# A change to a kernel

A Trainium2 kernel in Tile. Each change is traced through the code before it is run; then its result is given, and at the end why.

## The inputs

From the reference program:

~~~python
kernel_name = 'mk_adaln_d1_jaxref_r4_69b49a'
~~~

The reference program's inputs, by name, type and shape:

~~~text
L0_attn_out: float32 [4, 2048, 256]
L0_attn_Ww: float32 [256, 256]
L0_attn_Wr: float32 [256, 256]
L0_attn_decay: float32 [4]
L0_attn_log_alpha: float32 [4]
L0_ffn_w1_w: float32 [1024, 256]
L0_ffn_w1_s: float32 [1024]
L0_ffn_w2_w: float32 [1024, 256]
L0_ffn_w2_s: float32 [1024]
L0_ffn_h1_w: float32 [1024, 1024]
L0_ffn_h1_s: float32 [1024]
L0_ffn_h2_w: float32 [1024, 1024]
L0_ffn_h2_s: float32 [1024]
L0_ffn_w3_w: float32 [256, 1024]
L0_ffn_w3_s: float32 [256]
L0_c: float32 [4, 256]
L0_wmod: float32 [256, 1536]
~~~

## The kernel

This version passes the check below.

~~~python
from contextlib import ExitStack
import numpy as np
import concourse.bass as bass
import concourse.tile as tile
from concourse import mybir
from concourse._compat import with_exitstack
F32 = mybir.dt.float32
FR = mybir.dt.float32r
BF = mybir.dt.bfloat16
I32 = mybir.dt.int32
AF = mybir.ActivationFunctionType
ALU = mybir.AluOpType
AX = mybir.AxisListType
PSUM = bass.MemoryType.PSUM
DRAM = bass.MemoryType.DRAM
P = 128
C = 64
K = 32
IDENT, UNIT = 0, 128
KEPT = 128 + 8 * K
DIFF, STRICT, PROW, TAIL = (KEPT + n for n in (0, 64, 128, 192))
NCONST = KEPT + 193
def constants():
    i = np.arange(P)
    t = (i % C)[:, None]
    col = np.arange(C)[None, :]
    out = np.zeros((P, NCONST), np.float32)
    out[:, IDENT:IDENT + P] = np.eye(P)
    unit = np.zeros((P, 8, K), np.float32)
    for n in range(8):
        unit[i, n, 4 * n + i // K] = 1.0
    out[:, UNIT:UNIT + 8 * K] = unit.reshape(P, -1)
    out[:, DIFF:DIFF + C] = np.maximum(col - t, 0)
    out[:, STRICT:STRICT + C] = col > t
    out[:, PROW:PROW + C] = np.arange(C)
    out[:, TAIL] = C - 1 - i % C
    return out
def over(ap, dim, n):
    shape = list(ap.shape)
    shape.insert(dim, n)
    return ap.unsqueeze(dim).to_broadcast(shape)
@with_exitstack
def adaln_block_kernel(ctx: ExitStack, tc: tile.TileContext, x_in, ww, wr, decay, log_alpha, w1, w2, h1, h2, w3, scol,
                       s3, c_t, wmod, consts, out):
    nc = tc.nc
    B, T, D = x_in.shape
    H = decay.shape[0]
    HID = w1.shape[1]
    NK, NH = D // P, HID // P
    NS = T // C
    N = B * C
    EPS = 1e-5
    cp = ctx.enter_context(tc.tile_pool(name="const", bufs=1))
    ps2 = ctx.enter_context(tc.tile_pool(name="ps2", bufs=2, space=PSUM))
    ps1 = ctx.enter_context(tc.tile_pool(name="ps1", bufs=1, space=PSUM))
    pf = ctx.enter_context(tc.tile_pool(name="pf", bufs=3, space=PSUM))
    dp = ctx.enter_context(tc.tile_pool(name="dram", bufs=1, space=DRAM))
    kept = cp.tile([P, KEPT], F32, name="kept")
    ident = kept[:, IDENT:IDENT + P]
    unit = kept[:, UNIT:UNIT + 8 * K].rearrange("q (c i) -> q c i", i=K)
    wwT = cp.tile([P, NK, D], F32, name="wwT")
    wrT = cp.tile([P, NK, D], F32, name="wrT")
    sc = cp.tile([P, 4, NH], F32, name="sc")
    LT = cp.tile([P, 4, C], F32, name="LT")
    NLT = cp.tile([P, 4, C], F32, name="NLT")
    gpT = cp.tile([P, 2, C], F32, name="gpT")
    gtail = cp.tile([P, H], F32, name="gtail")
    gC = cp.tile([P, 2], F32, name="gC")
    mod = cp.tile([P, 4, 2, D], F32, name="mod")
    modT = cp.tile([P, 4, B], F32, name="modT")
    half = cp.tile([P, 8], F32, name="half")
    SA, CA, GA, GB = range(4)
    fw1 = cp.tile([P, NK, HID], FR, name="fw1")
    fw2 = cp.tile([P, NK, HID], FR, name="fw2")
    fh1 = cp.tile([P, NH, HID], FR, name="fh1")
    fh2 = cp.tile([P, NH, HID], FR, name="fh2")
    fw3 = cp.tile([P, NH, D], FR, name="fw3")
    flag = cp.tile([1, 1], I32, name="flag")
    ys = [cp.tile([P, 2, D], F32, name=f"y{n}") for n in range(4)]
    rks = [cp.tile([P, 2, D], F32, name=f"rk{n}") for n in range(2)]
    keys = cp.tile([P, 2, 2, 2, C + 1], F32, name="keys")
    v = cp.tile([P, 2, D], F32, name="v")
    rem = cp.tile([P, 2, D], F32, name="rem")
    rkg = cp.tile([P, 2, 2, 2, C], F32, name="rkg")
    hid = cp.tile([P, 2, D], F32, name="hid")
    wkgs = [cp.tile([P, 2, D], F32, name=f"wkg{n}") for n in range(2)]
    ITs = [cp.tile([P, 8, C], F32, name=f"IT{n}") for n in range(2)]
    NMTs = [cp.tile([P, 8, C], F32, name=f"NMT{n}") for n in range(2)]
    E = cp.tile([P, 8, C], F32, name="E")
    S = cp.tile([P, 2, 4, C], F32, name="S")
    U = cp.tile([P, K, K], F32, name="U")
    Z = cp.tile([P, 8, K], F32, name="Z")
    Dm = cp.tile([P, 8, K], F32, name="Dm")
    d1 = dp.tile([4, 8, K, K], F32, name="d1")
    d2 = dp.tile([K, 4, 8, K], F32, name="d2")
    nc.vector.memset(half, -0.5)
    nc.gpsimd.memset(keys, 0.0)
    nc.gpsimd.memset(S, 0.0)
    nc.gpsimd.memset(E, 0.0)
    nc.gpsimd.memset(wkgs[0], 0.0)
    ap = ctx.enter_context(tc.tile_pool(name="att", bufs=1))
    st = ctx.enter_context(tc.tile_pool(name="stats", bufs=2))
    mark = {}
    def after(name):
        return tc.issue_after(mark[name])
    def move(out, in_):
        mark["moved"] = nc.sync.dma_start(out=out, in_=in_).ins
    def flat(t):
        return t.rearrange("q n d -> q (n d)")
    def heads(t):
        return t.rearrange("q n (a d) -> q (n a) d", d=C)
    def load(s):
        for b in range(2):
            move(out=ys[s % 4][C * b:C * b + C],
                              in_=x_in[b::2, s * C:(s + 1) * C, :].rearrange("q t d -> t q d"))
    def moments(x):
        mv = st.tile([P, 2, 2], F32, tag="mv", name="mv")
        for n in range(2):
            bs = st.tile([P, 6], F32, tag="bs", name="bs")
            nc.vector.bn_stats(bs, x[:, n, :])
            nc.vector.bn_aggr(mv[:, n, :], bs)
        rs = st.tile([P, 2], F32, tag="rs", name="rs")
        nc.vector.tensor_scalar(rs, mv[:, :, 1], EPS, None, ALU.add)
        nc.gpsimd.tensor_tensor(rs, rs, half[:, 0:2], ALU.pow)
        return mv, rs
    def local_norms(s):
        x, rk = ys[s % 4], rks[s % 2]
        mv, rs = moments(x)
        for n in range(2):
            nc.vector.scalar_tensor_tensor(hid[:, n, :], x[:, n, :], mv[:, n, 0:1], mod[:, CA, n, :],
                                           ALU.subtract, ALU.mult)
            nc.vector.scalar_tensor_tensor(hid[:, n, :], hid[:, n, :], rs[:, n:n + 1], mod[:, SA, n, :],
                                           ALU.mult, ALU.add)
        sq = ap.tile([P, 2, D], F32, tag="tmp", name="sq")
        nc.scalar.activation(sq, hid, AF.Square)
        rn = st.tile([P, 8], F32, tag="rn", name="rn")
        nc.vector.tensor_reduce(rn, heads(sq), AX.X, ALU.add)
        mark["norms"] = nc.vector.tensor_scalar(rn, rn, 1e-24, None, ALU.max).ins
        nc.gpsimd.tensor_tensor(rn, rn, half, ALU.pow)
        nc.gpsimd.tensor_tensor(heads(rk), heads(hid), over(rn, 2, C), ALU.mult)
    def local_residual(s, h=None):
        x, h = ys[s % 4], hid if h is None else h
        t = ap.tile([P, 2, D], F32, tag="tmp", name="gh")
        nc.gpsimd.tensor_tensor(t, h, mod[:, GA], ALU.mult)
        nc.gpsimd.tensor_tensor(x, x, t, ALU.add)
    def local_keys(s, first=False):
        rk, wkg = rks[s % 2], wkgs[s % 2]
        tp = ps2.tile([P, 2, 2, 2, P], F32, tag="a2", name="tp")
        for a, src in enumerate((hid, rk)):
            for p in range(2):
                for n in range(2):
                    nc.tensor.transpose(tp[:, a, p, n, :], src[:, n, p * P:(p + 1) * P], ident)
        hT = ap.tile([P, 2, 2, P], F32, tag="hT", name="hT")
        nc.scalar.copy(hT, tp[:, 0])
        k4 = keys.rearrange("q p n b t -> q (p n b) t")
        if s > 0:
            nc.vector.tensor_copy(k4[:, :, 0:1], k4[:, :, C:C + 1])
        nc.scalar.copy(k4[:, :, 1:C + 1], tp[:, 1].rearrange("q p n (b t) -> q (p n b) t", t=C))
        nc.gpsimd.tensor_tensor(rkg.rearrange("q p n b t -> q p (n b) t"),
                                keys.rearrange("q p n b t -> q p (n b) t")[:, :, :, 1:C + 1], over(gpT, 2, 4), ALU.mult)
        for b in range(2):
            if s > 0:
                move(out=wkg[C * b:C * b + 1], in_=rks[(s - 1) % 2][C * b + C - 1:C * b + C])
            move(out=wkg[C * b + 1:C * b + C], in_=rk[C * b:C * b + C - 1])
        mark["keys"] = nc.gpsimd.tensor_tensor(wkg.rearrange("q n (a d) -> q n a d", d=C), wkg.rearrange("q n (a d) -> q n a d", d=C),
                                over(over(gtail, 1, 2), 3, C), ALU.mult).ins
        if not first:
            local_residual(s)
        return hT
    def local_values(s, hT):
        vp = ps1.tile([P, 2, D], F32, tag="a1", name="vp")
        for n in range(2):
            for k in range(NK):
                nc.tensor.matmul(vp[:, n, :], lhsT=hT[:, k, n, :], rhs=wwT[:, k, :], start=k == 0, stop=k == NK - 1)
        nc.scalar.copy(v, vp)
    def local_keys_values(s):
        local_values(s, local_keys(s))
    def local_grams(s):
        IT, NMT = ITs[s % 2], NMTs[s % 2]
        G = ps2.tile([P, 2, 2, 256], F32, tag="a2", name="G")
        for p in range(2):
            for n in range(2):
                for h in range(2):
                    r = slice(C * h, C * h + C)
                    for b in range(2):
                        mark["grams"] = nc.tensor.matmul(G[C * b:C * b + C, h, p, n * (C + 1):(n + 1) * (C + 1)],
                                         lhsT=keys[r, p, n, b, 0:C], rhs=keys[r, p, n, b, :], start=True, stop=True).ins
        g4 = G.rearrange("q h p m -> q (h p) m")[:, :, 0:2 * (C + 1)].rearrange("q a (n t) -> q a n t", t=C + 1)
        nc.vector.tensor_tensor(NMT.rearrange("q (a n) t -> q a n t", n=2), g4[:, :, :, 0:C], over(NLT, 2, 2), ALU.mult)
        mark["masked"] = nc.vector.tensor_tensor(IT.rearrange("q (a n) t -> q a n t", n=2), g4[:, :, :, 1:C + 1], over(LT, 2, 2),
                                ALU.mult).ins
        for b in range(2):
            for k in range(2):
                r = slice(C * b + K * k, C * b + K * k + K)
                move(out=d1[2 * b + k].rearrange("u j i -> j u i"), in_=NMT[r, :, K * k:K * k + K])
        for g in range(4):
            move(out=U[K * g:K * g + K], in_=d1.rearrange("x u j i -> (x u) j i"))
        nc.gpsimd.tensor_scalar(Z, unit, 1.0, None, ALU.mult)
    def local_inverse(s, j0, j1):
        for j in range(j0, j1):
            n, w = j // 4 + 1, K - 1 - j
            t = ap.tile([P, 8, K], F32, tag="zt", name="zt")
            nc.vector.tensor_tensor(t[:, 0:n, 0:w], Z[:, 0:n, j:j + 1].to_broadcast([P, n, w]),
                                    over(U[:, j, j + 1:K], 1, n), ALU.mult)
            mark["inverse"] = nc.vector.tensor_tensor(Z[:, 0:n, j + 1:K], Z[:, 0:n, j + 1:K], t[:, 0:n, 0:w],
                                                      ALU.add).ins
    def local_blocks(s):
        dst = d2.rearrange("(c g) x u i -> g (x u) c i", g=4)
        for g in range(4):
            move(out=dst[g], in_=Z[K * g:K * g + K])
        for b in range(2):
            for k in range(2):
                r = slice(C * b + K * k, C * b + K * k + K)
                move(out=E[r, :, K * k:K * k + K], in_=d2[:, 2 * b + k])
        nc.vector.transpose(Dm, E[:, :, 0:K])
    def local_merge1(s):
        NMT = NMTs[s % 2]
        yp = ps1.tile([P, 8, K], F32, tag="a1", name="yp")
        for u in range(8):
            for b in range(2):
                a = C * b
                nc.tensor.matmul(yp[a + K:a + C, u, :], lhsT=NMT[a:a + K, u, K:C], rhs=Dm[a:a + K, u, :],
                                 start=True, stop=True)
        Y = ap.tile([P, 8, K], F32, tag="Y", name="Y")
        for b in range(2):
            r = slice(C * b + K, C * b + C)
            nc.scalar.copy(Y[r], yp[r])
        return Y
    def local_merge2(s, Y):
        ep = ps1.tile([P, 8, K], F32, tag="a1", name="ep")
        for u in range(8):
            for b in range(2):
                a = C * b
                nc.tensor.matmul(ep[a:a + K, u, :], lhsT=Y[a + K:a + C, u, :], rhs=E[a + K:a + C, u, K:C],
                                 start=True, stop=True)
        for b in range(2):
            r = slice(C * b, C * b + K)
            nc.scalar.copy(E[r, :, K:C], ep[r])
    UNITS = [(p, n, h, b) for p in range(2) for n in range(2) for h in range(2) for b in range(2)]
    def at(p, h):
        return slice(P * p + C * h, P * p + C * h + C)
    def rec_state(s):
        R = ps2.tile([P, 2, 512], F32, tag="a2", name="R")
        O = ps2.tile([P, 2, 512], F32, tag="a2", name="O")
        for p, n, h, b in UNITS:
            r, m = slice(C * h, C * h + C), (2 * n + p) * C
            nc.tensor.matmul(R[C * b:C * b + C, h, m:m + C], lhsT=keys[r, p, n, b, 0:C], rhs=S[r, b, 2 * p + n, :],
                             start=True, stop=True)
        for p, n, h, b in UNITS:
            r, m = slice(C * h, C * h + C), (2 * p + n) * C
            nc.tensor.matmul(O[r, b, m:m + C], lhsT=S[r, b, 2 * p + n, :], rhs=rkg[r, p, n, b, :],
                             start=p == 0 and n == 0, stop=False, skip_group_check=True)
        by = "q n (p h e) -> q h (n p) e"
        nc.vector.tensor_tensor(rem.rearrange(by, p=2, h=2), v.rearrange(by, p=2, h=2),
                                R[:, :, 0:256].rearrange("q h (m e) -> q h m e", e=C), ALU.subtract)
        return rem, O
    def rec_values(s, r):
        V = ps1.tile([P, 2, D], F32, tag="a1", name="V")
        for p, n, h, b in UNITS:
            q, u = slice(C * b, C * b + C), 4 * h + 2 * p + n
            nc.tensor.matmul(V[q, n, at(p, h)], lhsT=E[q, u, :], rhs=r[q, n, at(p, h)], start=True, stop=True)
        vn = ap.tile([P, 2, D], F32, tag="vn", name="vn")
        nc.scalar.copy(vn, V)
        return vn
    def rec_update(s, vn, O):
        wkg, IT = wkgs[s % 2], ITs[s % 2]
        first = O is None
        if first:
            O = ps2.tile([P, 2, 512], F32, tag="a2", name="O")
        for p, n, h, b in UNITS:
            q, u, m = slice(C * b, C * b + C), 4 * h + 2 * p + n, (2 * p + n) * C
            nc.tensor.matmul(O[C * h:C * h + C, b, m:m + C], lhsT=vn[q, n, at(p, h)], rhs=IT[q, u, :],
                             start=first and p == 0 and n == 0, stop=True, skip_group_check=True)
        SS = ps2.tile([P, 2, 512], F32, tag="a2", name="SS")
        for p, n, h, b in UNITS:
            q, m = slice(C * b, C * b + C), (2 * p + n) * C
            nc.tensor.matmul(SS[C * h:C * h + C, b, m:m + C], lhsT=wkg[q, n, at(p, h)], rhs=vn[q, n, at(p, h)],
                             start=True, stop=True)
        oT = ap.tile([P, 4, 2, C], F32, tag="oT", name="oT")
        nc.scalar.copy(oT.rearrange("q m b t -> q b m t"), O[:, :, 0:256].rearrange("q b (m t) -> q b m t", t=C))
        for p in range(2):
            m = slice(2 * p, 2 * p + 2)
            nc.vector.scalar_tensor_tensor(S[:, :, m, :].rearrange("q b m e -> q b (m e)"),
                                           S[:, :, m, :].rearrange("q b m e -> q b (m e)"), gC[:, p:p + 1],
                                           SS[:, :, p * P:(p + 1) * P], ALU.mult, ALU.add)
        return oT
    def rec_out(s, oT):
        y = ys[s % 4]
        ap_ = ps1.tile([P, 2, D], F32, tag="a1", name="ap_")
        for n in range(2):
            for p in range(2):
                nc.tensor.matmul(ap_[:, n, :], lhsT=oT[:, 2 * p + n].rearrange("q b t -> q (b t)"), rhs=wrT[:, p, :],
                                 start=p == 0, stop=p == 1)
        t = ap.tile([P, 2, D], F32, tag="tmp", name="ga")
        nc.vector.tensor_tensor(t, ap_, mod[:, GA], ALU.mult)
        nc.gpsimd.tensor_tensor(y, y, t, ALU.add)
    def split(to, a, eng=None):
        nc.scalar.copy(to[0], a)
        (eng or nc.vector).tensor_tensor(to[1], a, to[0].bitcast(F32), ALU.subtract)
    def ffn_norm(s, xn=None):
        y = ys[s % 4]
        mv, rs = moments(y)
        xn = ap.tile([P, 2, D], F32, tag="vn", name="xn") if xn is None else xn
        for n in range(2):
            nc.vector.tensor_scalar(xn[:, n, :], y[:, n, :], mv[:, n, 0:1], rs[:, n:n + 1], ALU.subtract, ALU.mult)
        return xn
    def ffn_turn(s, xn, fp, exact):
        tp = ps1.tile([P, NK, 2, P], F32, tag="a1", name="tpf")
        for k in range(NK):
            for n in range(2):
                nc.tensor.transpose(tp[:, k, n, :], xn[:, n, k * P:(k + 1) * P], ident)
        hm = ap.tile([P, NK, B, C], F32, tag="hm", name="hm")
        for k in range(NK):
            for b in range(B):
                nc.scalar.activation(hm[:, k, b, :], tp[:, k, b // 2, C * (b % 2):C * (b % 2) + C], AF.Identity,
                                     bias=modT[:, k, b:b + 1], scale=modT[:, 2 + k, b:b + 1])
        hm = hm.rearrange("q k b t -> q k (b t)")
        if not exact:
            return hm.unsqueeze(1)
        hs = fp.tile([P, 2, NK, N], FR, tag="hs", name="hs", bufs=1)
        split([hs[:, 0], hs[:, 1]], hm)
        return hs
    class Ffn:
        def __init__(self, s, hs, fp, exact):
            self.s, self.a, self.fp, self.exact = s, hs, fp, exact
            self.parts = 2 if exact else 1
            self.next = None
        def weights(self, w, src, o, n):
            if self.exact:
                return w[:, :, o:o + n]
            t = self.fp.tile([P, src.shape[0] // P, n], F32, tag="w", name="w", bufs=3)
            move(out=t, in_=src[:, o:o + n].rearrange("(k p) o -> p k o", p=P))
            return t
        def acts(self, o):
            if o == 0:
                self.next = self.fp.tile([P, self.parts, NH, N], FR if self.exact else F32, tag="act", name="act")
            to = self.next[:, 0, o, :]
            if self.exact:
                to = self.fp.tile([P, N], F32, tag="raw", name="raw", bufs=3)
            return to
        def done(self, o, to, eng=None):
            if self.exact:
                split([self.next[:, 0, o, :], self.next[:, 1, o, :]], to, eng)
            if o == NH - 1:
                self.a = self.next
        def product(self, ps, w, lhs_is_w=True, at=None):
            k_n = w.shape[1]
            for k in range(k_n):
                for i in range(self.parts):
                    a = self.a[:, i, k, :] if at is None else self.a[:, i, k, at]
                    wk = w[:, k, :]
                    self.end = nc.tensor.matmul(
                        ps, lhsT=wk if lhs_is_w else a, rhs=a if lhs_is_w else wk,
                        start=k == 0 and i == 0, stop=k == k_n - 1 and i == self.parts - 1).ins
        def gated(self, o):
            ps = pf.tile([P, 2, N], F32, tag="f", name="ps1")
            for n, (w, src) in enumerate(((fw1, w1), (fw2, w2))):
                self.product(ps[:, n, :], self.weights(w, src, o * P, P))
            to = self.acts(o)
            sg = self.fp.tile([P, N], F32, tag="sg", name="sg", bufs=2)
            nc.scalar.activation(sg, ps[:, 0, :], AF.Silu, scale=sc[:, 0, o:o + 1])
            nc.vector.scalar_tensor_tensor(to, ps[:, 1, :], sc[:, 1, o:o + 1], sg, ALU.mult, ALU.mult)
            self.done(o, to, nc.gpsimd)
        def hidden(self, layer, o):
            w, src = ((fh1, h1), (fh2, h2))[layer]
            ps = pf.tile([P, 2, N], F32, tag="f", name="ps2")
            self.product(ps[:, 0, :], self.weights(w, src, o * P, P))
            to = self.acts(o)
            nc.scalar.activation(to, ps[:, 0, :], AF.Gelu, scale=sc[:, 2 + layer, o:o + 1])
            self.done(o, to)
        def last(self, n):
            if n == 0:
                self.ps = pf.tile([P, 2, D], F32, tag="f", name="ps3")
            for d in (0,) if self.exact else range(0, D, P):
                w = self.weights(fw3, w3, d, D if self.exact else P)
                self.product(self.ps[:, n, d:d + w.shape[2]], w, False, slice(n * P, n * P + P))
            y = ys[self.s % 4]
            end = self.s == NS - 1
            if n == 1 or end:
                m = slice(n, n + 1) if end else slice(0, 2)
                t = ap.tile([P, 2, D], F32, tag="hm", name="gb")
                nc.vector.tensor_tensor(t[:, m], self.ps[:, m], mod[:, GB, m], ALU.mult)
                (nc.vector if end else nc.gpsimd).tensor_tensor(y[:, m], y[:, m], t[:, m], ALU.add)
                for b in range(2):
                    rows = out[b::2, self.s * C:(self.s + 1) * C, :].rearrange("q t d -> t q d")
                    nc.sync.dma_start(out=rows[:, m], in_=y[C * b:C * b + C, m])
    with tc.tile_pool(name="setup", bufs=1) as su:
        cT = su.tile([P, NK, B], F32, name="cT")
        move(out=cT, in_=c_t.rearrange("(k p) b -> p k b", p=P))
        wmv = wmod.rearrange("(k p) o -> p k o", p=P)
        wm = [su.tile([P, NK, 2 * D], F32, tag="st", name="wm", bufs=8) for _ in range(3)]
        move(out=wm[0], in_=wmv[:, :, 0:2 * D])
        load(0)
        dec = su.tile([P, 2, H], F32, name="dec")
        move(out=dec[:, 0, :], in_=decay.partition_broadcast(P))
        move(out=kept, in_=consts[:, 0:KEPT])
        sk = su.tile([P, NCONST - KEPT], F32, name="sk")
        move(out=sk, in_=consts[:, KEPT:NCONST])
        def part(at, n):
            return sk[:, at - KEPT:at - KEPT + n]
        scT = su.tile([P, NK, B], F32, name="scT")
        nc.scalar.activation(scT, cT, AF.Silu)
        gam = su.tile([P, H], F32, name="gam")
        nc.scalar.activation(gam, dec[:, 0, :], AF.Sigmoid)
        lg = su.tile([P, H], F32, name="lg")
        nc.scalar.activation(lg, gam, AF.Ln)
        scb = su.tile([P, NK, B, C], F32, name="scb")
        nc.vector.tensor_copy(scb, over(scT, 3, C))
        def rows(n, k):
            return scb[:, k, 2 * n:2 * n + 2, :].rearrange("q b t -> q (b t)")
        for n in range(2):
            ps = pf.tile([P, 2, D], F32, tag="f", name="ps_mod")
            for k in range(NK):
                nc.tensor.matmul(ps, lhsT=rows(n, k), rhs=wm[0][:, k, :], start=k == 0, stop=k == NK - 1)
            nc.scalar.copy(mod[:, SA, n, :], ps[:, 0, :])
            nc.vector.tensor_scalar(mod[:, CA, n, :], ps[:, 1, :], 1.0, None, ALU.add)
        parts = []
        for to, of in ((fw1, w1), (fw2, w2), (fh1, h1), (fh2, h2), (fw3, w3)):
            src = of.rearrange("(k p) o -> p k o", p=P)
            per = 1024 // src.shape[2]
            parts += [(to[:, k:k + per, :], src[:, k:k + per, :]) for k in range(0, src.shape[1], per)]
        bad = pf.tile([1, 512], F32, tag="f", name="bad")
        ones = su.tile([P, 1], BF, name="ones")
        nc.vector.memset(ones, 1.0)
        staged, rounded = [], []
        def fetch(n):
            t = su.tile([P, 1024], F32, tag="st", name="st", bufs=8)
            staged.append(t)
            move(out=t.rearrange("q (k o) -> q k o", k=parts[n][0].shape[1]), in_=parts[n][1])
        def compare(n):
            got = parts[n][0].rearrange("q k o -> q (k o)")
            ne = su.tile([P, 1024], BF, tag="ne", name="ne", bufs=2)
            nc.vector.tensor_tensor(ne, staged[n], got.bitcast(F32), ALU.not_equal)
            for m in range(2):
                nc.tensor.matmul(bad, lhsT=ones, rhs=ne[:, 512 * m:512 * m + 512],
                                 start=n == 0 and m == 0, stop=n == len(parts) - 1 and m == 1)
        EARLY, FIRST, LATE = 3, 10, 18
        for n in range(EARLY):
            fetch(n)
        move(out=wwT, in_=ww.rearrange("(k p) o -> p k o", p=P))
        move(out=dec[:, 1, :], in_=log_alpha.partition_broadcast(P))
        for j in (1, 2):
            move(out=wm[j], in_=wmv[:, :, 2 * j * D:2 * (j + 1) * D])
        move(out=wrT, in_=wr.rearrange("(k p) o -> p k o", p=P))
        load(1)
        s3b = su.tile([P, D], F32, name="s3b")
        move(out=s3b, in_=s3.partition_broadcast(P))
        move(out=sc, in_=scol)
        for n in range(EARLY, FIRST):
            with after("moved"):
                fetch(n)
        lgc = su.tile([P, 2], F32, name="lgc")
        alc = su.tile([P, 2], F32, name="alc")
        for h in range(2):
            r = slice(C * h, C * h + C)
            nc.vector.tensor_copy(lgc[r, :], lg[r, :].rearrange("q (p h) -> q h p", h=2)[:, h, :])
        for p in range(2):
            nc.scalar.activation(gpT[:, p, :], part(PROW, C), AF.Exp, scale=lgc[:, p:p + 1])
            for h in range(2):
                head = 2 * p + h
                nc.scalar.activation(LT[:, 2 * h + p, :], part(DIFF, C), AF.Exp, scale=lg[:, head:head + 1])
        nc.scalar.activation(gtail, lg, AF.Exp, scale=part(TAIL, 1))
        nc.scalar.activation(gC, lgc, AF.Exp, scale=float(C))
        nc.vector.tensor_tensor(LT, LT, over(part(STRICT, C), 1, 4), ALU.mult)
        nc.vector.tensor_scalar(NLT, LT, -1.0, None, ALU.mult)
        local_norms(0)
        with after("moved"):
            hT = local_keys(0, True)
        with after("moved"):
            local_grams(0)
        for n in range(FIRST, LATE):
            with after("moved"):
                fetch(n)
        first = dict(mark)
        hid0 = ap.tile([P, 2, D], F32, tag="hm", name="hid0")
        nc.scalar.copy(hid0, hid)
        with tc.issue_after(first["masked"]):
            local_norms(1)
        local_inverse(0, 0, K - 1)
        first["inverse"] = mark["inverse"]
        with after("moved"):
            local_blocks(0)
        for n in range(LATE, len(parts)):
            with after("moved"):
                fetch(n)
        def held(*names):
            stack = ExitStack()
            for name in names:
                stack.enter_context(tc.issue_after(first[name]))
            return stack
        with held("grams"):
            local_values(0, hT)
        nc.scalar.copy(rem, v)
        for n in range(len(parts)):
            rounded.append(nc.scalar.copy(parts[n][0].rearrange("q k o -> q (k o)"), staged[n]))
            if n < 9:
                with tc.issue_after(first["norms"]):
                    compare(n)
        with held("inverse", "keys", "grams"):
            for h in range(2):
                r = slice(C * h, C * h + C)
                nc.vector.tensor_copy(alc[r, :], dec[r, 1, :].rearrange("q (p h) -> q h p", h=2)[:, h, :])
            nc.scalar.activation(alc, alc, AF.Exp)
            for j, to in ((2, GA), (5, GB)):
                for n in range(2):
                    ps = pf.tile([P, 2, D], F32, tag="f", name="ps_mod")
                    for k in range(NK):
                        nc.tensor.matmul(ps[:, 0, :], lhsT=rows(n, k), rhs=wm[j // 2][:, k, j % 2 * D:j % 2 * D + D],
                                         start=k == 0, stop=k == NK - 1)
                    raw = su.tile([P, D], F32, tag="raw", name="raw", bufs=4)
                    nc.scalar.copy(raw, ps[:, 0, :])
                    ab = su.tile([P, D], F32, tag="size", name="size", bufs=2)
                    nc.vector.scalar_tensor_tensor(ab, raw, -1.0, raw, ALU.mult, ALU.max)
                    nc.vector.tensor_scalar(ab, ab, 0.25, None, ALU.max)
                    nc.vector.tensor_scalar(raw, raw, 0.0, 2.0, ALU.is_ge, ALU.mult)
                    nc.vector.scalar_tensor_tensor(mod[:, to, n, :], raw, -1.0, ab, ALU.add, ALU.mult)
            nc.vector.tensor_tensor(mod[:, GB], mod[:, GB], over(s3b, 1, 2), ALU.mult)
            psT = ps1.tile([P, 512], F32, tag="a1", name="ps_modT")
            for n in range(4):
                for k in range(NK):
                    at_ = 3 * D + n * P
                    nc.tensor.matmul(psT[:, n * B:n * B + B], lhsT=wm[at_ // (2 * D)][:, k, at_ % (2 * D):at_ % (2 * D) + P],
                                     rhs=scT[:, k, :], start=k == 0, stop=k == NK - 1)
            nc.vector.tensor_copy(modT[:, 0:2, :], psT[:, 0:2 * B])
            nc.vector.tensor_scalar(modT[:, 2:4, :], psT[:, 2 * B:4 * B], 1.0, None, ALU.add)
            for p in range(2):
                nc.vector.tensor_scalar(wrT[:, p, :], wrT[:, p, :], alc[:, p:p + 1], None, ALU.mult)
            local_residual(0, hid0)
        local_values(1, local_keys(1))
        with held("inverse"):
            for n in range(9, len(parts)):
                compare(n)
        some = su.tile([1, 1], F32, name="some")
        nc.vector.tensor_reduce(some, bad, AX.X, ALU.add)
        nc.vector.tensor_scalar(flag, some, 0.0, None, ALU.is_gt)
        Y = local_merge1(0)
        local_merge2(0, Y)
        vn = rec_values(0, rem)
        with held("inverse"):
            local_grams(1)
        rec_out(0, rec_update(0, vn, None))
        ffn_norm(0, rks[0])
    val = nc.values_load(flag, min_val=0, max_val=1)
    INV = 3
    def steps(exact):
        with tc.tile_pool(name="ffn", bufs=2) as fp:
            hs = ffn_turn(0, rks[0], fp, exact)
            r, O = rec_state(1)
            local_inverse(1, 0, K - 1)
            local_blocks(1)
            load(2)
            local_norms(2)
            for s in range(NS):
                f = Ffn(s, hs, fp, exact)
                one, two, three = s + 1 < NS, s + 2 < NS, s + 3 < NS
                if three:
                    load(s + 3)
                f.gated(0)
                f.gated(1)
                if two:
                    with tc.issue_after(f.end):
                        hT = local_keys(s + 2)
                for q in range(2, NH):
                    f.gated(q)
                if two:
                    with tc.issue_after(f.end):
                        local_grams(s + 2)
                if one:
                    with tc.issue_after(f.end):
                        Y = local_merge1(s + 1)
                j = 0
                for q in range(16):
                    with tc.issue_after(f.end):
                        if one:
                            if q == 2:
                                local_merge2(s + 1, Y)
                            if q == 3:
                                vn = rec_values(s + 1, r)
                            if q == 5:
                                oT = rec_update(s + 1, vn, O)
                            if q == 7:
                                rec_out(s + 1, oT)
                            if q == 9:
                                xn = ffn_norm(s + 1)
                            if q == 11:
                                hs = ffn_turn(s + 1, xn, fp, exact)
                        if two:
                            if q == 8:
                                local_values(s + 2, hT)
                        if three:
                            if q == 12:
                                local_norms(s + 3)
                    f.hidden(q // 8, q % 8)
                    if two and q >= INV:
                        local_inverse(s + 2, j, min(j + 2, K - 1))
                        j = min(j + 2, K - 1)
                if two:
                    local_inverse(s + 2, j, K - 1)
                    local_blocks(s + 2)
                    with tc.issue_after(f.end):
                        r, O = rec_state(s + 2)
                f.last(0)
                f.last(1)
    with tc.If(val == 0) as cmp:
        steps(True)
    with cmp.Else():
        steps(False)
def kernel(**inputs):
    import concourse.bacc as _bacc
    from concourse.bass_utils import run_bass_kernel_spmd as _run
    g = {k: np.asarray(v) for k, v in inputs.items()}
    scales = np.stack([g[f"L0_ffn_{k}_s"].reshape(-1, P) for k in ("w1", "w2", "h1", "h2")])
    given = {
        "x": g["L0_attn_out"], "ww": g["L0_attn_Ww"].T, "wr": g["L0_attn_Wr"].T, "decay": g["L0_attn_decay"],
        "log_alpha": g["L0_attn_log_alpha"], "w1": g["L0_ffn_w1_w"].T, "w2": g["L0_ffn_w2_w"].T,
        "h1": g["L0_ffn_h1_w"].T, "h2": g["L0_ffn_h2_w"].T, "w3": g["L0_ffn_w3_w"].T,
        "scol": scales.transpose(2, 0, 1), "s3": g["L0_ffn_w3_s"], "c_t": g["L0_c"].T, "wmod": g["L0_wmod"],
        "consts": constants(),
    }
    nc = _bacc.Bacc("TRN2", target_bir_lowering=False, num_devices=1)
    arrays, args = {}, []
    for name, a in given.items():
        a = np.ascontiguousarray(a)
        arrays[f"in_{name}_dram"] = a
        args.append(nc.dram_tensor(f"in_{name}_dram", a.shape, mybir.dt.from_np(a.dtype), kind="ExternalInput").ap())
    shape = g["L0_attn_out"].shape
    args.append(nc.dram_tensor("out_0_dram", shape, F32, kind="ExternalOutput").ap())
    with tile.TileContext(nc, schedule_with_timeline_sim=True) as tc:
        adaln_block_kernel(tc, *args)
    r = _run(nc, [arrays], core_ids=[0])
    return r.results[0]["out_0_dram"]
~~~

## The check

Each version is built for the chip and then run in the instruction-level simulator with its race detector on. The run must end, and the outputs must be finite and agree with the reference within bounds. A version can fail by a data race, a semaphore race, a deadlock, NaN or inf, wrong values, a read of memory that it has not written, or a refusal by the build. The simulator fills memory that was never written with NaN and refuses most reads of bytes that still belong to an earlier tile. Tile gives a tile its slot at its first write; tiles of one tag take their slots in the order in which the code first writes them, while other ready work may be reordered; a deadlock over slots is found when the kernel is built. The race detector takes semaphore waits and drains, with what follows from them, as order. Queue order serves between TensorE's matmuls and transposes, except in the row-tile case below; on another engine it does not order a compute instruction's write after an earlier compute instruction's read, whatever the distance. It also counts as data races, when nothing orders them, two engines on one PSUM bank and 32-partition quadrant, reads included; two matmuls from different row tiles of one tiling mode into one bank and quadrant; and two Pool instructions in which different Q7 cores both read or both write the same 16 partitions, the cores being counted from each operand's start partition. A wait on an engine's compute instruction covers its earlier compute instructions. Most reads of SBUF or PSUM bytes last written under another tensor's name are refused, padding included.

## Change 1, to the kernel above

~~~diff
--- before.py
+++ after.py
@@ -16,8 +16,8 @@
 P = 128
 C = 64
 K = 32
-IDENT, UNIT = 0, 128
-KEPT = 128 + 8 * K
+IDENT = 0
+KEPT = 128
 DIFF, STRICT, PROW, TAIL = (KEPT + n for n in (0, 64, 128, 192))
 NCONST = KEPT + 193
 def constants():
@@ -26,10 +26,6 @@
     col = np.arange(C)[None, :]
     out = np.zeros((P, NCONST), np.float32)
     out[:, IDENT:IDENT + P] = np.eye(P)
-    unit = np.zeros((P, 8, K), np.float32)
-    for n in range(8):
-        unit[i, n, 4 * n + i // K] = 1.0
-    out[:, UNIT:UNIT + 8 * K] = unit.reshape(P, -1)
     out[:, DIFF:DIFF + C] = np.maximum(col - t, 0)
     out[:, STRICT:STRICT + C] = col > t
     out[:, PROW:PROW + C] = np.arange(C)
@@ -57,9 +53,8 @@
     dp = ctx.enter_context(tc.tile_pool(name="dram", bufs=1, space=DRAM))
     kept = cp.tile([P, KEPT], F32, name="kept")
     ident = kept[:, IDENT:IDENT + P]
-    unit = kept[:, UNIT:UNIT + 8 * K].rearrange("q (c i) -> q c i", i=K)
     wwT = cp.tile([P, NK, D], F32, name="wwT")
-    wrT = cp.tile([P, NK, D], F32, name="wrT")
+    wrT = cp.tile([P, 2, NK, D], F32, name="wrT")
     sc = cp.tile([P, 4, NH], F32, name="sc")
     LT = cp.tile([P, 4, C], F32, name="LT")
     NLT = cp.tile([P, 4, C], F32, name="NLT")
@@ -151,7 +146,9 @@
                 for n in range(2):
                     nc.tensor.transpose(tp[:, a, p, n, :], src[:, n, p * P:(p + 1) * P], ident)
         hT = ap.tile([P, 2, 2, P], F32, tag="hT", name="hT")
-        nc.scalar.copy(hT, tp[:, 0])
+        nc.scalar.copy(hT[:, :, 0, :], tp[:, 0, :, 0, :])
+        nc.scalar.copy(hT[:, :, 1, :].rearrange("q p (b t) -> q p b t", t=C)[:, :, ::-1, :],
+                       tp[:, 0, :, 1, :].rearrange("q p (b t) -> q p b t", t=C))
         k4 = keys.rearrange("q p n b t -> q (p n b) t")
         if s > 0:
             nc.vector.tensor_copy(k4[:, :, 0:1], k4[:, :, C:C + 1])
@@ -195,7 +192,10 @@
                 move(out=d1[2 * b + k].rearrange("u j i -> j u i"), in_=NMT[r, :, K * k:K * k + K])
         for g in range(4):
             move(out=U[K * g:K * g + K], in_=d1.rearrange("x u j i -> (x u) j i"))
-        nc.gpsimd.tensor_scalar(Z, unit, 1.0, None, ALU.mult)
+        nc.gpsimd.memset(Z, 0.0)
+        diag = Z.rearrange("q c i -> q (c i)")
+        for g in range(4):
+            nc.gpsimd.memset(diag[K * g:K * g + K, g::K + 4], 1.0)
     def local_inverse(s, j0, j1):
         for j in range(j0, j1):
             n, w = j // 4 + 1, K - 1 - j
@@ -208,23 +208,29 @@
         dst = d2.rearrange("(c g) x u i -> g (x u) c i", g=4)
         for g in range(4):
             move(out=dst[g], in_=Z[K * g:K * g + K])
+        E4, D4 = (t.rearrange("q (a n) i -> q a n i", n=2) for t in (E, Dm))
         for b in range(2):
             for k in range(2):
-                r = slice(C * b + K * k, C * b + K * k + K)
-                move(out=E[r, :, K * k:K * k + K], in_=d2[:, 2 * b + k])
-        nc.vector.transpose(Dm, E[:, :, 0:K])
+                for n in range(2):
+                    r = slice(C * (b ^ n) + K * k, C * (b ^ n) + K * k + K)
+                    move(out=E4[r, :, n, K * k:K * k + K],
+                         in_=d2[:, 2 * b + k].rearrange("j (a n) i -> j a n i", n=2)[:, :, n, :])
+        nc.vector.transpose(D4[:, :, 0, :], E4[:, :, 0, 0:K])
+        for b in range(2):
+            nc.vector.transpose(D4[C * b:C * b + K, :, 1, :], E4[C * (1 - b):C * (1 - b) + K, :, 1, 0:K])
     def local_merge1(s):
         NMT = NMTs[s % 2]
-        yp = ps1.tile([P, 8, K], F32, tag="a1", name="yp")
+        yp = ps2.tile([P, 2, 512], F32, tag="a2", name="yp")
         for u in range(8):
             for b in range(2):
-                a = C * b
-                nc.tensor.matmul(yp[a + K:a + C, u, :], lhsT=NMT[a:a + K, u, K:C], rhs=Dm[a:a + K, u, :],
+                a, e, n, m = C * b, C * (b ^ u % 2), u % 2, u // 2 * K
+                nc.tensor.matmul(yp[e + K:e + C, n, m:m + K], lhsT=NMT[a:a + K, u, K:C], rhs=Dm[a:a + K, u, :],
                                  start=True, stop=True)
         Y = ap.tile([P, 8, K], F32, tag="Y", name="Y")
         for b in range(2):
             r = slice(C * b + K, C * b + C)
-            nc.scalar.copy(Y[r], yp[r])
+            nc.scalar.copy(Y.rearrange("q (a n) i -> q n a i", n=2)[r],
+                           yp[r, :, 0:4 * K].rearrange("q n (a i) -> q n a i", i=K))
         return Y
     def local_merge2(s, Y):
         ep = ps1.tile([P, 8, K], F32, tag="a1", name="ep")
@@ -237,6 +243,8 @@
             r = slice(C * b, C * b + K)
             nc.scalar.copy(E[r, :, K:C], ep[r])
     UNITS = [(p, n, h, b) for p in range(2) for n in range(2) for h in range(2) for b in range(2)]
+    BY_NH = [(p, n, h, b) for p in range(2) for b in range(2) for n in range(2) for h in range(2)]
+    BY_NB = [(p, n, h, b) for p in range(2) for h in range(2) for n in range(2) for b in range(2)]
     def at(p, h):
         return slice(P * p + C * h, P * p + C * h + C)
     def rec_state(s):
@@ -244,40 +252,46 @@
         O = ps2.tile([P, 2, 512], F32, tag="a2", name="O")
         for p, n, h, b in UNITS:
             r, m = slice(C * h, C * h + C), (2 * n + p) * C
-            nc.tensor.matmul(R[C * b:C * b + C, h, m:m + C], lhsT=keys[r, p, n, b, 0:C], rhs=S[r, b, 2 * p + n, :],
+            e = C * (b ^ n)
+            nc.tensor.matmul(R[e:e + C, h, m:m + C], lhsT=keys[r, p, n, b, 0:C], rhs=S[r, b, 2 * p + n, :],
                              start=True, stop=True)
-        for p, n, h, b in UNITS:
-            r, m = slice(C * h, C * h + C), (2 * p + n) * C
-            nc.tensor.matmul(O[r, b, m:m + C], lhsT=S[r, b, 2 * p + n, :], rhs=rkg[r, p, n, b, :],
-                             start=p == 0 and n == 0, stop=False, skip_group_check=True)
+        for p, n, h, b in BY_NH:
+            r, o, m = slice(C * h, C * h + C), C * (h ^ n), (2 * p + b) * C
+            nc.tensor.matmul(O[o:o + C, n, m:m + C], lhsT=S[r, b, 2 * p + n, :], rhs=rkg[r, p, n, b, :],
+                             start=True, stop=True)
+        oT = ap.tile([P, 4, 2, C], F32, tag="oT", name="oT")
+        nc.scalar.copy(oT.rearrange("q (p n) b t -> q n p (b t)", n=2),
+                       O[:, :, 0:256].rearrange("q n (p c) -> q n p c", p=2))
         by = "q n (p h e) -> q h (n p) e"
         nc.vector.tensor_tensor(rem.rearrange(by, p=2, h=2), v.rearrange(by, p=2, h=2),
                                 R[:, :, 0:256].rearrange("q h (m e) -> q h m e", e=C), ALU.subtract)
-        return rem, O
+        return rem, oT
     def rec_values(s, r):
-        V = ps1.tile([P, 2, D], F32, tag="a1", name="V")
+        V = ps2.tile([P, 2, 512], F32, tag="a2", name="V")
+        for p, n, h, b in BY_NB:
+            q, e, u = slice(C * b, C * b + C), C * (b ^ n), 4 * h + 2 * p + n
+            nc.tensor.matmul(V[q, n, at(p, h)], lhsT=E[e:e + C, u, :], rhs=r[e:e + C, n, at(p, h)],
+                             start=True, stop=True)
+        vn = ap.tile([P, 2, D], F32, tag="vn", name="vn")
+        nc.scalar.copy(vn, V[:, :, 0:D])
+        return vn
+    def rec_update(s, vn, oT):
+        wkg, IT = wkgs[s % 2], ITs[s % 2]
+        new = ps2.tile([P, 2, 2, 256], F32, tag="a2", name="new")
+        OI, SS = new[:, :, 0, :], new[:, :, 1, :]
         for p, n, h, b in UNITS:
-            q, u = slice(C * b, C * b + C), 4 * h + 2 * p + n
-            nc.tensor.matmul(V[q, n, at(p, h)], lhsT=E[q, u, :], rhs=r[q, n, at(p, h)], start=True, stop=True)
-        vn = ap.tile([P, 2, D], F32, tag="vn", name="vn")
-        nc.scalar.copy(vn, V)
-        return vn
-    def rec_update(s, vn, O):
-        wkg, IT = wkgs[s % 2], ITs[s % 2]
-        first = O is None
-        if first:
-            O = ps2.tile([P, 2, 512], F32, tag="a2", name="O")
-        for p, n, h, b in UNITS:
-            q, u, m = slice(C * b, C * b + C), 4 * h + 2 * p + n, (2 * p + n) * C
-            nc.tensor.matmul(O[C * h:C * h + C, b, m:m + C], lhsT=vn[q, n, at(p, h)], rhs=IT[q, u, :],
-                             start=first and p == 0 and n == 0, stop=True, skip_group_check=True)
-        SS = ps2.tile([P, 2, 512], F32, tag="a2", name="SS")
+            q, o, u, m = slice(C * b, C * b + C), C * (h ^ n), 4 * h + 2 * p + n, (2 * p + n) * C
+            nc.tensor.matmul(OI[o:o + C, b, m:m + C], lhsT=vn[q, n, at(p, h)], rhs=IT[q, u, :], start=True, stop=True)
         for p, n, h, b in UNITS:
             q, m = slice(C * b, C * b + C), (2 * p + n) * C
             nc.tensor.matmul(SS[C * h:C * h + C, b, m:m + C], lhsT=wkg[q, n, at(p, h)], rhs=vn[q, n, at(p, h)],
                              start=True, stop=True)
-        oT = ap.tile([P, 4, 2, C], F32, tag="oT", name="oT")
-        nc.scalar.copy(oT.rearrange("q m b t -> q b m t"), O[:, :, 0:256].rearrange("q b (m t) -> q b m t", t=C))
+        new4 = OI.rearrange("q b (m t) -> q m b t", t=C)
+        if oT is None:
+            oT = ap.tile([P, 4, 2, C], F32, tag="oT", name="oT")
+            nc.vector.tensor_copy(oT, new4)
+        else:
+            nc.vector.tensor_tensor(oT, new4, oT, ALU.add)
         for p in range(2):
             m = slice(2 * p, 2 * p + 2)
             nc.vector.scalar_tensor_tensor(S[:, :, m, :].rearrange("q b m e -> q b (m e)"),
@@ -289,7 +303,7 @@
         ap_ = ps1.tile([P, 2, D], F32, tag="a1", name="ap_")
         for n in range(2):
             for p in range(2):
-                nc.tensor.matmul(ap_[:, n, :], lhsT=oT[:, 2 * p + n].rearrange("q b t -> q (b t)"), rhs=wrT[:, p, :],
+                nc.tensor.matmul(ap_[:, n, :], lhsT=oT[:, 2 * p + n].rearrange("q b t -> q (b t)"), rhs=wrT[:, n, p, :],
                                  start=p == 0, stop=p == 1)
         t = ap.tile([P, 2, D], F32, tag="tmp", name="ga")
         nc.vector.tensor_tensor(t, ap_, mod[:, GA], ALU.mult)
@@ -441,7 +455,9 @@
         move(out=dec[:, 1, :], in_=log_alpha.partition_broadcast(P))
         for j in (1, 2):
             move(out=wm[j], in_=wmv[:, :, 2 * j * D:2 * (j + 1) * D])
-        move(out=wrT, in_=wr.rearrange("(k p) o -> p k o", p=P))
+        move(out=wrT[:, 0], in_=wr.rearrange("(k p) o -> p k o", p=P))
+        for h in range(2):
+            move(out=wrT[C * (1 - h):C * (1 - h) + C, 1], in_=wr.rearrange("(k h p) o -> h p k o", h=2, p=C)[h])
         load(1)
         s3b = su.tile([P, D], F32, name="s3b")
         move(out=s3b, in_=s3.partition_broadcast(P))
@@ -450,7 +466,7 @@
             with after("moved"):
                 fetch(n)
         lgc = su.tile([P, 2], F32, name="lgc")
-        alc = su.tile([P, 2], F32, name="alc")
+        alc = su.tile([P, 2, 2], F32, name="alc")
         for h in range(2):
             r = slice(C * h, C * h + C)
             nc.vector.tensor_copy(lgc[r, :], lg[r, :].rearrange("q (p h) -> q h p", h=2)[:, h, :])
@@ -499,7 +515,8 @@
         with held("inverse", "keys", "grams"):
             for h in range(2):
                 r = slice(C * h, C * h + C)
-                nc.vector.tensor_copy(alc[r, :], dec[r, 1, :].rearrange("q (p h) -> q h p", h=2)[:, h, :])
+                for n in range(2):
+                    nc.vector.tensor_copy(alc[r, n, :], dec[r, 1, :].rearrange("q (p h) -> q h p", h=2)[:, h ^ n, :])
             nc.scalar.activation(alc, alc, AF.Exp)
             for j, to in ((2, GA), (5, GB)):
                 for n in range(2):
@@ -524,7 +541,8 @@
             nc.vector.tensor_copy(modT[:, 0:2, :], psT[:, 0:2 * B])
             nc.vector.tensor_scalar(modT[:, 2:4, :], psT[:, 2 * B:4 * B], 1.0, None, ALU.add)
             for p in range(2):
-                nc.vector.tensor_scalar(wrT[:, p, :], wrT[:, p, :], alc[:, p:p + 1], None, ALU.mult)
+                for n in range(2):
+                    nc.vector.tensor_scalar(wrT[:, n, p, :], wrT[:, n, p, :], alc[:, n, p:p + 1], None, ALU.mult)
             local_residual(0, hid0)
         local_values(1, local_keys(1))
         with held("inverse"):
~~~

### Trace

**Step 1. Hunks, in order.**
1. `unit` and its constant leave; `KEPT` 384 to 128.
2. `wrT` becomes `[P, 2, NK, D]`.
3. `hT` is filled by two ScalarE copies, n=1 with `::-1` over b.
4. `Z` is set by one full Pool memset and four memsets at partitions 0/32/64/96.
5. `local_blocks`: eight loads into `E4`, three transposes into `D4`.
6. `local_merge1`: `yp` moves to tag a2, two banks.
7. `rec_state`: R rows swapped for n=1, O gets bank n, and `oT` is copied there.
8. `rec_values`: V in a2. `rec_update`: one tile `new` for OI and SS.
9. `rec_out`, `wrT` loads, `alc` `[P,2,2]`, and scaling per n.

**Step 2. Constants.** `NCONST` = 128+193 = 321; `sk` reads `consts[:, 128:321]`, and `part` subtracts `KEPT`. The only user of `unit` was the Z line, now replaced. This closes.

**Step 3. Z.** `diag[K*g:K*g+K, g::K+4]` hits g, g+36, ..., g+252: eight ones, the last at 255 for g=3. The old unit had column 4n+g of block n, flat 32n+4n+g. The values are equal.

**Step 4. SBUF bytes, D=256, HID=1024, B=4 (from the layouts), 32-byte padding.** Const pool: kept 512, wwT 2048, wrT 4096, sc 128, LT and NLT 2048, gpT 512, gtail and gC 64, mod 8192, modT and half 96, FFN weights 90112, flag 32, ys 8192, rks 4096, keys 2080, v/rem/rkg/hid 8192, wkgs/ITs/NMTs 12288, E and S 4096, U/Z/Dm 6144: 152928. Att: 12288. Stats: 256. Setup: st 32768, ne 4096, raw 4096, size 2048, scb 2048, s3b 1024, sk 800, small ones 288: 47168. Total 212640 against about 212,800, so about 200 bytes are left. The Trainium skill's SBUF page gives about 208 KiB usable. The FFN pool (41984) is smaller than setup. It fits, narrowly.

**Step 5. PSUM.** ps2 a2 is 4096 bytes, two slots, four banks; ps1 one; pf three: eight. `yp`, `V` and `new` are each 4096 bytes and do not widen the tag.

**Step 6. hT and v.** For n=1, block b of `hT` holds batch 1-b, so `vp` row block b, n=1, holds batch b^1. Chunk 0 copies `v` to `rem` in that layout. The output AP has a negative middle step. ScalarE reads PSUM and writes SBUF legally. Whether the builder's slice accepts `::-1` is not printed, and no printed line forbids it.

**Step 7. E and Dm.** Loads put batch b, n=1, at `C*(b^n)+K*k`. The source `d2[:, 2*b+k]` is `[32, 8, 32]`, split to u=2a+n, which matches `[32, 4, 32]`. The n=0 transpose covers all rows. The n=1 transposes take E rows 64..95 to Dm rows 0..31 for b=0, and E 0..31 to Dm 64..95 for b=1. Are the unwritten Dm rows 32..63 and 96..127 of n=1 read? Merge1 reads `Dm[a:a+K, u, :]` with a = 0 or 64 only. None is read unwritten.

**Step 8. merge1 and merge2.** u=0,b=0: row 0 to bank 0 quadrant 32. u=1,b=0: row 0 to bank 1 quadrant 96. u=1,b=1: row 64 to bank 1 quadrant 32. u=7,b=1: bank 1, columns 96..127. Each bank and quadrant sees one row tile. The Y copy maps bank n, column block a, to u=2a+n. Merge2 takes Y and E rows a+K..a+C, both batch b^1 for n=1, and writes E rows a..a+K: one batch, consistent.

**Step 9. rec_state.** R is in bank h from row tile h, columns (2n+p)*64, and rows e match the swapped `v`; the subtraction pairs equal batches. O is in bank n, quadrant pair h^n, row tile h, hence one row tile per place. Every matmul is `start=True, stop=True` on its own columns. Clearing `has_written` there harms nothing, since no group stays open. The copy gives oT[:, 2p+n, b] = O[:, n, (2p+b)*64..], with head h at rows 64*(h^n).

**Step 10. rec_values.** For n=1, b=0 the operands are E[64:128] and r[64:128], both batch 0; output is rows 0..63 of bank 1. Bank n, pair b, always comes from row tile b^n. `vn` is back in natural layout.

**Step 11. rec_update.** Bank b holds OI in columns 0..255 and SS in 256..511, all from row tile b. OI lands at o=64*(h^n), column (2p+n)*64, the layout of `oT`. The add has one PSUM input. Chunk 0 copies instead. SS stays natural, so S stays natural. VectorE reading OI beside PE writing SS shares a bank within one tile; Tile serializes that.

**Step 12. Output.** For n=1 rows 64*(1-h) hold head h; the load sends wr's h slice to those rows of `wrT[:, 1]`. `alc[r, n]` takes head column h^n: row half 0, n=1 takes h=1. Both agree with `oT`. All 128 rows of `wrT[:, 1]` are written.

**Step 13. Slots.** Setup a2 order: tp(0), G(0), tp(1), yp, V, G(1), new. Loop: tp, G, yp, V, new, R, O. Each is emptied by ScalarE or VectorE before a third is needed; O is freed by the copy to `oT`, no longer held across iterations. The single `oT` slot: rec_out(s+1) at q=7 reads it before rec_state(s+2) rewrites it, and rec_out(0) precedes rec_state(1). No cycle.

**Step 14. Pool neighbours.** Could the memset at start partition 32, whose core 0 writes 32..47, race with the full memset, whose core 2 writes them? The bytes overlap in Z, so Tile records a WAW dependency and supplies the wait. The four diagonal memsets touch disjoint partitions. A following full-width Pool instruction writes another tensor on those partitions with other cores and has no byte dependency on Z. If the detector judges partitions rather than bytes, this pair is unordered unless another wait covers it. The printed lines do not settle whether another wait covers it, so it stays a residual risk. The next reader of Z is VectorE, through a dependency.

**Step 15. Weighing.** The swapped layouts agree everywhere from `hT` to `wrT`; no bank takes two row tiles, and space holds by about 200 bytes. The riskiest new access is the Pool memset at partitions 32..127 after the full one, closed for Z by its dependency on `nc.gpsimd.memset(Z, 0.0)`. Next come the `::-1` slice and the narrow space. The forecast is a pass, with a data race as the main alternative.

Verdict before the run: it passes the check (chance of passing: 69 in 100).

### Result

The version passed the check.

## Why change 1 passed

A near version failed with a data race:

~~~text
PsumBankConflict: PSUM bank conflict (core 0): PE WRITE(yp_643) and the earlier PE WRITE(yp_643) both use PSUM bank 4, partitions 96-127, and nothing orders them: the earlier instruction is PE instruction #130 and engine PE is only synchronized with PE instructions through #120. PSUM collision: two Tensor Engine matmuls from different row tiles (stationary operands at SBUF partitions 64 and 0, tiling mode 32x32) write the same PSUM bank quadrant (partitions 96-127 and 96-127) without ordering. The PE array runs different row tiles of one tiling mode concurrently; on trn2 this is NRT error 1004 (PSUM_COLLISION) at 4 or more fp32 columns per matmul and silently wrong sums at 1-2 columns.
[cut]
~~~

From that version to this one (the hunks that bear on the fault; 2 others are left out):

~~~diff
--- before.py
+++ after.py
@@ -221,14 +221,15 @@
     def local_merge1(s):
         NMT = NMTs[s % 2]
-        yp = ps1.tile([P, 8, K], F32, tag="a1", name="yp")
+        yp = ps2.tile([P, 2, 512], F32, tag="a2", name="yp")
         for u in range(8):
             for b in range(2):
-                a, e = C * b, C * (b ^ u % 2)
-                nc.tensor.matmul(yp[e + K:e + C, u, :], lhsT=NMT[a:a + K, u, K:C], rhs=Dm[a:a + K, u, :],
+                a, e, n, m = C * b, C * (b ^ u % 2), u % 2, u // 2 * K
+                nc.tensor.matmul(yp[e + K:e + C, n, m:m + K], lhsT=NMT[a:a + K, u, K:C], rhs=Dm[a:a + K, u, :],
                                  start=True, stop=True)
         Y = ap.tile([P, 8, K], F32, tag="Y", name="Y")
         for b in range(2):
             r = slice(C * b + K, C * b + C)
-            nc.scalar.copy(Y[r], yp[r])
+            nc.scalar.copy(Y.rearrange("q (a n) i -> q n a i", n=2)[r],
+                           yp[r, :, 0:4 * K].rearrange("q n (a i) -> q n a i", i=K))
         return Y
     def local_merge2(s, Y):
~~~

The near version broke in `local_merge1`. The swap sends batch b, odd u, to the other row half: `e = C * (b ^ u % 2)`. Partitions 96-127 therefore receive even u from the stationary operand at partition 64 (b=1) and odd u from the one at partition 0 (b=0).

The near version kept all eight u in `yp = ps1.tile([P, 8, K], ...)`, 1024 bytes in one bank. Its run reported two PE writes to `yp_643`, bank 4, partitions 96-127, from row tiles 64 and 0. The message does not name u; neighbouring u of unlike parity are likely.

The passing version sets `n = u % 2` and writes `yp[e + K:e + C, n, m:m + K]` in a `[P, 2, 512]` tile, one 2 KiB bank per n. Bank 0 gets row tile 0 at 32-63 and 64 at 96-127; bank 1 gets the reverse. In the kernel before the change, output rows followed `a = C * b`, so one bank sufficed.

The deciding rule is in the check, the message and the Trainium skill's PSUM page: queue order does not separate different row tiles of one tiling mode in one bank and quadrant. R (bank h), O and V (bank n), and `new` (bank b) also give each bank and quadrant one row tile. The pass is a simulator result; a chip run is not run.

The trace in hindsight. The forecast was right. Step 8 decided it, with "Each bank and quadrant sees one row tile", and steps 9 to 11 did the same for R, O, V and `new`.

Step 15 is false in "no bank takes two row tiles": `yp` bank 0 takes tile 0 at 32-63 and tile 64 at 96-127; what holds is one row tile per bank and quadrant.

The space sum recounts to 212640, leaving about 200 bytes.

The result settles that the builder takes the `::-1` output, that the space fits, and that the detector reports nothing for the Pool memsets, which step 14 left open. That memset order on a chip is not run.

To carry over. When a change moves matmul outputs to other partitions while their operands stay put, list for each PSUM bank and 32-partition quadrant the row tiles that write it; if two appear, look for a separate bank or an ordering wait.
